# A change to a kernel

A Trainium2 kernel in raw Bass. Each change is traced through the code before it is run; then its result is given, and at the end why.

## The inputs

From the reference program:

~~~python
kernel_name = 'mk_conv_preact_d4_conv_nchw64_r2_d1e8b8'
~~~

The reference program's inputs, by name, type and shape:

~~~text
x: float32 [32, 32, 32, 32]
L0_conv_Wg: float32 [32, 8]
L0_conv_bg: float32 [8]
L0_conv_Wexp: float32 [8, 32, 32, 3, 3]
L0_conv_bexp: float32 [8, 32]
L1_conv_w_route: float32 [4, 32]
L1_conv_b_route: float32 [4]
L1_conv_w_experts: float32 [4, 32, 32, 3, 3]
L2_conv_codebook: float32 [512, 32]
L3_conv_w_grid: float32 [18, 32]
L3_conv_b_grid: float32 [18]
L3_conv_w_conv: float32 [32, 32, 3, 3]
~~~

## The kernel

This version passes the check below. Parts that the changes do not touch are left out, as marked.

~~~python
from contextlib import ExitStack
import numpy as np
import concourse.bass as bass
from concourse import mybir
ALU = mybir.AluOpType
ACT = mybir.ActivationFunctionType
AX = mybir.AxisListType
F32 = mybir.dt.float32
U32 = mybir.dt.uint32
BF16 = mybir.dt.bfloat16
F16 = mybir.dt.float16
B, C, H, W = 32, 32, 32, 32
PIX = H * W
IMG = 4
GROUPS = B // IMG
P = IMG * C
PS = 8
NV = H // PS + 1
PATCHES = NV * NV
WIN = PS + 2
G0 = NV * PS + 2
WROW = WIN * WIN
CUT = PS * WIN
E0 = 8
HALF = 4
ROWN = NV * PS * PS
E1 = 4
G1 = W + 2
TAPS = 9
CODES = 512
CCH = CODES // 128
TILES = PIX // 128
CORN = 4
CHUNKS = -(-(W + 1) * G1 // 128)
TROWS = CHUNKS * 128
XP3 = TROWS + G1 + 2
ROW = TAPS * CORN * C
TC = TAPS * C
EPS = 1e-5
RING = 8
GROUP_TILES = 32
WHOLE = float(3 << 22)
PARTS = 3
INPUTS = ["x", "Wg", "bg", "Wexp", "bexp", "w_route", "b_route", "w_mix", "codebook", "codebook_t",
          "w_grid", "b_grid", "w_conv", "ident", "pick_expert", "sum_experts", "same_image",
          "code_iota", "first_rank", "grid"]
def build(nc, A):
    ctx = ExitStack()
    with ctx:
        def sb(name, shape, dt=F32):
            return ctx.enter_context(nc.sbuf_tensor(name, shape, dt))
        def bank(name):
            return ctx.enter_context(nc.psum_tensor(name, [128, 512], F32))
        def sem(name):
            return ctx.enter_context(nc.semaphore(name))
        ident = sb("ident_sb", [128, 128])
# ... lines 57 to 61 left out
        grid = sb("grid_sb", [128, 2, TILES * TAPS])
# ... lines 63 to 69 left out
        cb2 = sb("cb2", [128, CODES])
# ... lines 71 to 73 left out
        wgrid = sb("wgrid", [128, IMG * 2 * TAPS])
        bgrid = sb("bgrid", [128, 2 * TAPS])
        wc = sb("wc", [128, 3, C])
        xres = sb("xres", [128, PIX])
        xfin = sb("xfin", [128, 2, PIX])
        stats = sb("stats", [128, 2, 6])
        mv = sb("mv", [128, 2])
# ... lines 81 to 84 left out
        arena = sb("arena", [128, IMG * PATCHES * CUT])
        xs0 = arena[0:3 * C, :].rearrange("p (i n s) -> p i n s", i=IMG, s=CUT)
        cells = arena[:, 0:IMG * TROWS].rearrange("p (i n q c) -> p i n q c", i=IMG, q=CORN, c=C)
        cbsq = xfin[0:C, 1, 0:CODES]
        iota_f = xfin[:, 0, 0:CODES]
        codes_rest = xfin[:, 0, CODES:CODES + CCH * C]
        qx = arena[:, 0:PIX].rearrange("p (t c) -> p t c", c=128)
# ... lines 92 to 109 left out
        xs2 = sb("xs2", [128, IMG, 128])
# ... lines 111 to 113 left out
        top = sb("top", [128, 2, 8])
        code = sb("code", [128, 2, 8], U32)
        q2 = sb("q2", [128, PIX])
        xp3 = sb("xp3", [128, XP3])
        pos = sb("pos", [128, 2, IMG, TILES * TAPS])
        cell = sb("cell", [128, 2, IMG, TILES * TAPS])
        over = sb("over", [128, 2, IMG, TILES * TAPS])
        idx = sb("idx_sb", [128, 2, IMG, TILES, TAPS], U32)
        wq = sb("wq", [128, 2, IMG, TILES, TAPS * CORN])
        ring = sb("ring", [128, RING, ROW])
        pair = sb("pair", [128, TAPS, 2, C])
        samp = sb("samp", [128, 2, TC])
        samp_t = sb("samp_t", [128, 3, 128])
        fin = sb("fin", [128, PIX])
        P0, P1, P2, P3, P4, P5, PT, PO = [bank(f"bank{n}") for n in range(8)]
        PP = [P0, P1, P2, P3, P4]
        SCORES = [P0, P1, P3, P5]
        CELLS = [P2, P3, P4]
        win_dram = nc.dram_tensor("windows", [IMG, C * PATCHES, WROW], F32).ap()
        sum_dram = nc.dram_tensor("window_means", [IMG, C * PATCHES], F32).ap()
        y_dram = nc.dram_tensor("y_patches", [IMG, C * PATCHES, PS * PS], F32).ap()
        table = [[nc.dram_tensor(f"cells_{h}_{i}", [TROWS, CORN * C], F32).ap() for i in range(IMG)] for h in range(2)]
        loaded = sem("loaded")
        loaded_later = sem("loaded_later")
        zeroed = sem("zeroed")
        sq_ready = sem("sq_ready")
# ... lines 140 to 175 left out
        score_done = sem("score_done")
        onehot_ready = sem("onehot_ready")
# ... lines 178 to 186 left out
        cells_sb = sem("cells_sb")
        tabled = [sem(f"tabled{i}") for i in range(IMG)]
        idx_ready = sem("idx_ready")
        consumed = sem("consumed")
        gathered = [sem(f"gathered{t}") for t in range(RING)]
        samp_ready = sem("samp_ready")
        samp_turned = sem("samp_turned")
# ... lines 194 to 199 left out
        SLOTS = {"windows": (0, 1), "route": (1, 3), "conv1": (10, 13), "scores": (13, 14), "norm3": (16, 18),
                 "rest": (18, GROUP_TILES)}
        ROW_SLOTS = {0: {1: 3}, 1: {1: 4}, 2: {1: 5}, 3: {0: 6, 2: 7}, 4: {1: 8}}
        Y_SLOT = 9
        SCORE_SLOTS = {2: 14, 5: 15}
        @block.sync
        def _(sp):
            for dst, src in (
                (ident[:], A["ident"]), (pick[:], A["pick_expert"]), (sume[:], A["sum_experts"]),
                (same[:], A["same_image"]), (rank[:], A["first_rank"]), (grid[:], A["grid"]),
                (w0[:], A["Wexp"]), (bexp[:], A["bexp"]), (bg[:], A["bg"].partition_broadcast(PATCHES)),
            ):
                sp.dma_start(dst, src).then_inc(loaded, 16)
            sp.wait_ge(zeroed, 1)
            for i in range(IMG):
                r = slice(C * i, C * (i + 1))
                sp.dma_start(wg[r, E0 * i:E0 * (i + 1)], A["Wg"]).then_inc(loaded, 16)
            for i in range(IMG):
                r = slice(C * i, C * (i + 1))
                sp.dma_start(wgrid[r, 2 * TAPS * i:2 * TAPS * (i + 1)], A["w_grid"]).then_inc(loaded, 16)
            def store(b, i):
                if b < 0:
                    return
                sp.wait_ge(fin_ready, IMG * b + i + 1)
                sp.dma_start(A["out"][P * b + C * i:P * b + C * (i + 1), :],
                             fin[C * i:C * (i + 1), :]).then_inc(stored[i], 16)
            def front(g):
                sp.wait_ge(wsum_ready, g + 1)
                sp.dma_start(sum_dram.rearrange("i (c n) -> (i c) n", c=C), wsum[:]).then_inc(wsum_out, 16)
                sp.wait_ge(wsum_out, 16 * (g + 1))
                sp.dma_start(feat[:].rearrange("n (i c) -> n i c", i=IMG),
                             sum_dram.rearrange("i (n c) -> n i c", c=C)).then_inc(feat_loaded, 16)
                sp.wait_ge(win_ready, g + 1)
                if g > 0:
                    sp.wait_ge(xs0_loaded, 16 * 3 * IMG * g)
                for i in range(IMG):
                    sp.dma_start(win_dram[i].rearrange("(c n) s -> c (n s)", c=C),
                                 win[C * i:C * (i + 1)].rearrange("p n s -> p (n s)")).then_inc(win_out[i], 16)
                if g > 0:
                    for i in range(IMG):
                        sp.wait_ge(tabled[i], 16 * g)
                for i in range(IMG):
                    sp.wait_ge(win_out[i], 16 * (g + 1))
                    for dy in range(3):
                        sp.dma_start(xs0[C * dy:C * (dy + 1), i, :, :],
                                     win_dram[i].rearrange("(p c) s -> c p s", c=C)[:, :, dy * WIN:dy * WIN + CUT]
                                     ).then_inc(xs0_loaded, 16)
                most = (NV - 1) * NV
                full = most * C // PATCHES
                for part, (rows, n0, n1, c0, c1) in enumerate(
                        ((NV - 1, 0, most, 0, full), (NV, most, PATCHES, full, C))):
                    sp.wait_ge(yc_done, NV * g + rows)
                    if part == 0 and g > 0:
                        sp.wait_ge(y_in, 16 * 2 * IMG * g)
                    for i in range(IMG):
                        sp.dma_start(y_dram[i].rearrange("(p c) s -> c p s", c=C)[:, n0:n1],
                                     yc[C * i:C * (i + 1), PS * PS * n0:PS * PS * n1].rearrange(
                                         "c (p s) -> c p s", s=PS * PS)).then_inc(y_out[i], 16)
                    for i in range(IMG):
                        sp.wait_ge(y_out[i], 16 * (2 * g + part + 1))
                        sp.dma_start(yb[C * i + c0:C * i + c1, :],
                                     y_dram[i].rearrange("(c n) s -> c (n s)", c=C)[c0:c1]).then_inc(y_in, 16)
                sp.wait_ge(cells_sb, CHUNKS * (g + 1))
                for i in range(IMG):
                    sp.dma_start(table[g % 2][i].rearrange("(n p) c -> p n c", p=128),
                                 cells[:, i].rearrange("p n q c -> p n (q c)")).then_inc(tabled[i], 16)
                for i in range(IMG):
                    store(g - 1, i)
            for g in range(GROUPS):
                front(g)
            for i in range(IMG):
                store(GROUPS - 1, i)
            for i in range(IMG):
                sp.wait_ge(stored[i], 16 * GROUPS)
        @block.gpsimd
        def _(pool):
# ... lines 276 to 288 left out
            for g in range(GROUPS):
                for n in range(GROUP_TILES):
                    i, t = divmod(n, TILES)
                    if t == 0:
                        pool.wait_ge(idx_ready, 2 * g + min(i, 1) + 1)
                        pool.wait_ge(tabled[i], 16 * (g + 1))
                    full = GROUP_TILES * g + n - RING + 1
                    if full > 0:
                        pool.wait_ge(consumed, full)
                    for k in range(TAPS):
                        pool.indirect_dma_start(
                            ring[:, n % RING, CORN * C * k:CORN * C * (k + 1)], None, table[g % 2][i],
                            bass.IndirectOffsetOnAxis(ap=idx[:, g % 2, i, t, k:k + 1], axis=0),
                        ).then_inc(gathered[n % RING], 16)
        @block.scalar
        def _(act):
            def load_x(g):
                if g == GROUPS:
                    return
                if g > 0:
                    act.wait_ge(x3_ready, g)
                act.dma_start(xres[:], A["x"][P * g:P * (g + 1), :]).then_inc(x_loaded, 16)
            def root(g, n):
                act.wait_ge(var_ready, 4 * g + n + 1)
                act.activation(sd[:], ve[:], ACT.Sqrt).then_inc(sd_ready, 1)
            def copy_result(b, n):
                N = GROUP_TILES * b + n
                i, t = divmod(n, TILES)
                r = slice(C * i, C * (i + 1))
                if t == 0 and b > 0:
                    act.wait_ge(stored[i], 16 * b)
                act.wait_ge(conv3_done, N + 1)
                act.copy(fin[r, 128 * t:128 * (t + 1)], PO[r, 0:128]).then_inc(result_sb, 1)
            def copy_samples(b, n):
                N = GROUP_TILES * b + n
                act.wait_ge(samp_turned, N + 1)
                if N > 0:
                    act.wait_ge(conv3_done, N)
                act.copy(samp_t[:, 0:2, :], PT[:, 0:256].rearrange("p (r n) -> p r n", r=2)).then_inc(samp_sb, 1)
                act.copy(samp_t[0:C, 2, :], PT[0:C, 256:384]).then_inc(samp_sb, 1)
            def tiles(b, first, end):
                if b < 0:
                    return
                for n in range(first, end):
                    if n > 0:
                        copy_result(b, n - 1)
                    copy_samples(b, n)
                if end == GROUP_TILES:
                    copy_result(b, end - 1)
            def front(g):
                b = g - 1
# ... lines 340 to 344 left out
                def relu(v, i):
                    n = IMG * (NV * g + v) + i
                    for h in range(2):
                        act.wait_ge(conv0_done, 2 * n + h + 1)
                        act.activation(ex0[:, i, h, :], PP[2 * (i % 2) + h][:, 0:ROWN], ACT.Relu,
                                       bias=bexp[:, h:h + 1]).then_inc(relu_done, 1)
                def sums(v):
                    act.wait_ge(sum0_done, NV * g + v + 1)
                    if v == 0:
                        for i in range(IMG):
                            act.wait_ge(win_out[i], 16 * (g + 1))
                    act.copy(yc[:, v * ROWN:(v + 1) * ROWN], P4[:, 0:ROWN]).then_inc(yc_done, 1)
# ... lines 357 to 373 left out
                def stage(t, i):
                    n = IMG * (TILES * g + t) + i
                    if n >= IMG:
                        act.wait_ge(score_done, n - IMG + 1)
                    act.copy(xs2[0:C, i, :], xn2[C * i:C * (i + 1), 128 * t:128 * (t + 1)]).then_inc(staged2, 1)
                def turn(t, i):
                    n = IMG * (TILES * g + t) + i
                    act.wait_ge(turned, n + 1)
                    if n >= 2:
                        act.wait_ge(q_done, n - 1)
                    act.copy(onehot_t[:, i % 2, :], P2[:, :]).then_inc(turned_sb, 1)
                def codes_out(t):
                    act.wait_ge(q_done, IMG * (TILES * g + t + 1))
                    act.copy(qx[:, t, :], P4[:, 0:128]).then_inc(qx_ready, 1)
# ... lines 388 to 410 left out
                             ).then_inc(cells_sb, 1)
                load_x(g + 1)
                tiles(b, *SLOTS["norm3"])
                tiles(b, *SLOTS["rest"])
            load_x(0)
            for g in range(GROUPS):
                front(g)
            tiles(GROUPS - 1, 0, GROUP_TILES)
        @block.vector
        def _(dve):
            def norm(g, n, src, dst):
                for h in range(2):
                    dve.bn_stats(stats[:, h, :], src[:, h * 512:(h + 1) * 512])
                dve.drain()
                dve.bn_aggr(mv[:], stats[:])
                dve.drain()
                dve.tensor_scalar(ve[:], mv[:, 1:2], EPS, None, ALU.add).then_inc(var_ready, 1)
                dve.wait_ge(sd_ready, 4 * g + n + 1)
                dve.reciprocal(nr[:, 0:1], sd[:])
# ... lines 430 to 443 left out
            def prepare():
# ... lines 445 to 455 left out
                for k in range(PARTS):
                    dve.tensor_copy(codes_b[:, k, :], codes[:] if k == 0 else codes_rest)
                    dve.drain()
                    if k < PARTS - 1:
                        dve.tensor_tensor(codes_rest, codes[:] if k == 0 else codes_rest, codes_b[:, k, :],
                                          ALU.subtract)
                        dve.drain()
                dve.tensor_tensor(cbsq, cb2[0:C, :], cb2[0:C, :], ALU.mult).then_inc(sq_ready, 1)
                dve.wait_ge(norms_ready, 1)
                dve.tensor_copy(cb2[C:C + 1, :], P5[C:C + 1, :])
                dve.tensor_scalar(cb2[0:C, :], cb2[0:C, :], 2.0, None, ALU.mult)
            def samples(b, n):
                N = GROUP_TILES * b + n
                i, t = divmod(n, TILES)
                s = n % RING
                dve.wait_ge(gathered[s], 16 * TAPS * (N // RING + 1))
                q = ring[:, s, :].rearrange("p (n c) -> p n c", c=C)
                w = wq[:, b % 2, i, t, :].unsqueeze(2)
                dve.tensor_tensor(q, q, w.broadcast_to([128, TAPS * CORN, C]), ALU.mult)
                dve.drain()
                q = ring[:, s, :].rearrange("p (k y n) -> p k y n", k=TAPS, y=2)
                dve.tensor_tensor(pair[:].rearrange("p k x c -> p k (x c)"), q[:, :, 0], q[:, :, 1], ALU.add
                                  ).then_inc(consumed, 1)
                dve.drain()
                if N >= 2:
                    dve.wait_ge(samp_turned, N - 1)
                dve.tensor_tensor(samp[:, n % 2, :].rearrange("p (k c) -> p k c", c=C), pair[:, :, 0], pair[:, :, 1],
                                  ALU.add).then_inc(samp_ready, 1)
            def add_x(b, i):
                dve.wait_ge(result_sb, GROUP_TILES * b + TILES * (i + 1))
                r = slice(C * i, C * (i + 1))
                dve.tensor_tensor(fin[r, :], fin[r, :], xfin[r, b % 2, :], ALU.add).then_inc(fin_ready, 1)
            def tiles(b, first, end):
                if b < 0:
                    return
                for n in range(first, end):
                    samples(b, n)
                    if n % TILES == 1 and n > TILES:
                        add_x(b, n // TILES - 1)
                if end == GROUP_TILES:
                    add_x(b, IMG - 1)
            def front(g):
# ... lines 498 to 528 left out
                def per_image(t):
                    return t.unsqueeze(2).broadcast_to([PATCHES, IMG, E0])
# ... lines 531 to 553 left out
                def gate(v, i):
                    n = IMG * (NV * g + v) + i
                    dve.wait_ge(relu_done, 2 * (n + 1))
                    e = ex0[:, i].rearrange("p h (n s) -> p h n s", s=PS * PS)
                    r = rtb[:, 2 * i:2 * i + 2, NV * v:NV * (v + 1)].unsqueeze(3)
                    dve.tensor_tensor(e, e, r.broadcast_to([128, 2, NV, PS * PS]), ALU.mult).then_inc(gated, 1)
# ... lines 560 to 596 left out
                for h in range(2):
                    dve.wait_ge(conv1_done, 2 * g + h + 1)
                    x = xres[:, 512 * h:512 * (h + 1)]
                    dve.tensor_tensor(x, x, PP[1 + h][:, :], ALU.add).then_inc(x2_ready, 1)
                dve.drain()
                if g > 0:
# ... lines 603 to 605 left out
                def pair_of_units(t, i):
                    n = IMG * (TILES * g + t) + i
                    for j in range(2):
                        dve.wait_ge(score_done, n + j + 1)
                        dve.max(top[:, j, :], SCORES[i + j][:, :])
                    dve.drain()
                    for j in range(2):
                        dve.max_index(code[:, j, :], top[:, j, :], SCORES[i + j][:, :])
                    dve.drain()
                    for j in range(2):
                        if n + j >= 2:
                            dve.wait_ge(turned, n + j - 1)
                        dve.tensor_scalar(onehot[:, j, :], iota[:], code[:, j, 0:1], None, ALU.is_equal
                                          ).then_inc(onehot_ready, 1)
                for t in range(TILES):
                    pair_of_units(t, 0)
# ... lines 622 to 640 left out
                def cells_of(i, j):
                    ht = TILES // 2
                    for h in range(2):
                        for a in range(2):
                            src = PP[h][:, 0:ht * IMG * 2 * TAPS].rearrange(
                                "p (t i k a) -> p a i t k", t=ht, i=IMG, a=2)[:, a, i:j]
                            dst = pos[:, a, i:j].rearrange("p i (t k) -> p i t k", k=TAPS)[:, :, ht * h:ht * (h + 1), :]
                            at = grid[:, a].rearrange("p (t k) -> p t k", k=TAPS)[:, ht * h:ht * (h + 1)].unsqueeze(1)
                            dve.tensor_tensor(dst, src, at.broadcast_to([128, j - i, ht, TAPS]), ALU.add)
                    dve.drain()
                    p, f, o = pos[:, :, i:j], cell[:, :, i:j], over[:, :, i:j]
                    dve.tensor_scalar(p, p, (W - 1) / 2, (W - 1) / 2 + 1, ALU.mult, ALU.add)
                    dve.drain()
                    dve.tensor_scalar(p, p, 0.0, float(W + 1), ALU.max, ALU.min)
                    dve.drain()
                    dve.tensor_scalar(f, p, float(W), WHOLE, ALU.min, ALU.add)
                    dve.drain()
                    dve.scalar_tensor_tensor(out=o, in0=f, scalar=WHOLE, in1=p, op0=ALU.subtract, op1=ALU.is_gt)
                    dve.drain()
                    dve.scalar_tensor_tensor(out=f, in0=f, scalar=WHOLE, in1=o, op0=ALU.subtract, op1=ALU.subtract)
                    dve.drain()
                    dve.scalar_tensor_tensor(out=idx[:, g % 2, i:j].rearrange("p i t k -> p i (t k)"),
                                             in0=cell[:, 1, i:j], scalar=float(G1), in1=cell[:, 0, i:j],
                                             op0=ALU.mult, op1=ALU.add).then_inc(idx_ready, 1)
                cells_of(0, 1)
                cells_of(1, IMG)
                dve.tensor_tensor(pos[:], pos[:], cell[:], ALU.subtract)
                dve.drain()
                dve.tensor_scalar(over[:], pos[:], -1.0, 1.0, ALU.mult, ALU.add)
                dve.drain()
                for q in range(CORN):
                    wy = (pos if q // 2 else over)[:, 1].rearrange("p i n -> p (i n)")
                    wx = (pos if q % 2 else over)[:, 0].rearrange("p i n -> p (i n)")
                    dve.tensor_tensor(wq[:, g % 2].rearrange("p i t (k q) -> p (i t k) q", q=CORN)[:, :, q], wx, wy,
                                      ALU.mult)
                dve.drain()
                tiles(b, *SLOTS["rest"])
# ... lines 678 to 681 left out
        def _(pe):
            def convolve(b, n):
                N = GROUP_TILES * b + n
                i = n // TILES
                pe.wait_ge(samp_sb, 2 * (N + 1))
                if N > 0:
                    pe.wait_ge(result_sb, N)
                for r in range(3):
                    k = min(128, TC - 128 * r)
                    m = pe.matmul(PO[C * i:C * (i + 1), 0:128], wc[0:k, r, :], samp_t[0:k, r, :],
                                  start=(r == 0), stop=(r == 2))
                m.then_inc(conv3_done, 1)
            def turn_samples(b, n):
                N = GROUP_TILES * b + n
                pe.wait_ge(samp_ready, N + 1)
                for r in range(3):
                    k = min(128, TC - 128 * r)
                    m = pe.transpose(PT[0:k, 128 * r:128 * (r + 1)], samp[:, n % 2, 128 * r:128 * r + k], ident[:])
                m.then_inc(samp_turned, 1)
            def tiles(b, first, end):
                if b < 0:
                    return
                for n in range(first, end):
                    if n > 0:
                        convolve(b, n - 1)
                    turn_samples(b, n)
                if end == GROUP_TILES:
                    convolve(b, end - 1)
            def front(g):
                b = g - 1
                tiles(b, *SLOTS["windows"])
                pe.wait_ge(feat_loaded, 16 * (g + 1))
                if g == 0:
                    pe.wait_ge(loaded, LOADS)
                pe.transpose(P0[:, 128:128 + PATCHES], feat[:], ident[0:PATCHES, 0:PATCHES]).then_inc(feat_turned, 1)
                pe.wait_ge(feat_sb, g + 1)
                pe.matmul(P0[0:PATCHES, 0:IMG * E0], feat_t[:], wg[:], start=True, stop=True).then_inc(logit_ready, 1)
                pe.wait_ge(route_ready, 2 * g + 1)
                pe.transpose(P0[0:IMG * E0, 64:64 + PATCHES], lg[:, 5].rearrange("p i e -> p (i e)"),
# ... lines 721 to 733 left out
                def conv(v, i):
                    n = IMG * (NV * g + v) + i
                    if n >= 2:
                        pe.wait_ge(relu_done, 2 * (n - 1))
                    for h in range(2):
                        for dx in range(3):
                            a = xs0[:, i, NV * v:NV * (v + 1), dx:CUT]
                            a = bass.AP(a.tensor, a.offset, [a.ap[0], [CUT, NV], [WIN, PS], [1, PS]])
                            m = pe.matmul(PP[2 * (i % 2) + h][:, 0:ROWN], w0[:, dx, h, :], a,
                                          start=(dx == 0), stop=(dx == 2))
                        m.then_inc(conv0_done, 1)
                def add_up(v):
                    pe.wait_ge(gated, IMG * (NV * g + v + 1))
                    if NV * g + v > 0:
                        pe.wait_ge(yc_done, NV * g + v)
                    for h in range(2):
                        for i in range(IMG):
                            m = pe.matmul(P4[C * i:C * (i + 1), 0:ROWN], sume[:], ex0[:, i, h, :],
                                          start=(h == 0), stop=(h == 1))
                    m.then_inc(sum0_done, 1)
# ... lines 754 to 779 left out
                def scores(t, i):
                    n = IMG * (TILES * g + t) + i
                    pe.wait_ge(staged2, n + 1)
                    if n >= IMG:
                        pe.wait_ge(onehot_ready, n - IMG + 1)
                    pe.matmul(SCORES[i][:, :], xs2[:, i, :], cb2[:], start=True, stop=True).then_inc(score_done, 1)
                def turn(t, i):
                    n = IMG * (TILES * g + t) + i
                    pe.wait_ge(onehot_ready, n + 1)
                    if n > 0:
                        pe.wait_ge(turned_sb, n)
                    for c in range(CCH):
                        m = pe.matmul(P2[:, 128 * c:128 * (c + 1)], onehot[:, i % 2, 128 * c:128 * (c + 1)],
                                      ident_b[:], start=True, stop=True)
                    m.then_inc(turned, 1)
                def pick_code(t, i):
                    n = IMG * (TILES * g + t) + i
                    pe.wait_ge(turned_sb, n + 1)
                    if i == 0 and TILES * g + t > 0:
                        pe.wait_ge(qx_ready, TILES * g + t)
                    for c in range(CCH):
                        for k in range(PARTS):
                            m = pe.matmul(P4[:, C * i:C * (i + 1)], onehot_t[:, i % 2, 128 * c:128 * (c + 1)],
                                          codes_b[:, k, C * c:C * (c + 1)],
                                          start=(c == 0 and k == 0), stop=(c == CCH - 1 and k == PARTS - 1))
                    m.then_inc(q_done, 1)
# ... lines 806 to 813 left out
                        tiles(b, SCORE_SLOTS[t - 1], SCORE_SLOTS[t - 1] + 1)
                for t in range(TILES):
                    if t == 0:
                        pe.wait_ge(qx_ready, TILES * g + 4)
                    if t == 4:
                        for i in range(IMG):
                            if i < IMG - 1:
                                turn(TILES - 1, i + 1)
                            pick_code(TILES - 1, i)
                        pe.wait_ge(qx_ready, TILES * (g + 1))
# ... lines 824 to 838 left out
                        m = pe.transpose(CELLS[k % 3][:, 128 * q:128 * (q + 1)], xp3[:, at:at + 128], ident[:])
                    m.then_inc(cells_t, 1)
                tiles(b, *SLOTS["norm3"])
                tiles(b, *SLOTS["rest"])
            for g in range(GROUPS):
                front(g)
            tiles(GROUPS - 1, 0, GROUP_TILES)
LOADS = 16 * (9 + 2 * IMG)
LOADS_LATER = 16 * (2 * IMG + 5 + 3)
def constants():
    f = np.float32
    pick = np.zeros((IMG * E0, 2 * IMG, 128), f)
    for i in range(IMG):
        for e in range(E0):
            pick[i * E0 + e, 2 * i + e // HALF, (e % HALF) * C:(e % HALF + 1) * C] = 1
    grid = np.zeros((128, 2, TILES, TAPS), f)
    base = np.linspace(-1.0, 1.0, W, dtype=f)
    koff = np.linspace(-2 / (W - 1), 2 / (W - 1), 3, dtype=f)
    for t in range(TILES):
        for p in range(128):
            y, x = divmod(128 * t + p, W)
            for k in range(TAPS):
                grid[p, 0, t, k] = base[x] + koff[k % 3]
                grid[p, 1, t, k] = base[y] + koff[k // 3]
    return {
        "ident": np.eye(128, dtype=f),
        "pick_expert": pick,
        "sum_experts": np.tile(np.eye(C, dtype=f), (HALF, 1)),
        "same_image": np.kron(np.eye(IMG, dtype=f), np.ones((C, C), f)),
        "code_iota": np.tile(np.arange(CODES, dtype=f), (128, 1)),
        "first_rank": np.tile(np.arange(E0, 0, -1, dtype=f), (PATCHES, IMG, 1)),
        "grid": grid.reshape(128, 2, TILES * TAPS),
    }
def kernel(**inputs):
    import concourse.bacc as bacc
    from concourse.bass_utils import run_bass_kernel_spmd
    a = {k: np.asarray(v) for k, v in inputs.items()}
    arrays = {
        "x": a["x"].reshape(B * C, PIX),
        "Wg": a["L0_conv_Wg"],
        "bg": np.broadcast_to(a["L0_conv_bg"], (IMG, E0)),
        "Wexp": a["L0_conv_Wexp"].transpose(3, 2, 4, 0, 1).reshape(3 * C, 3, 2, HALF * C),
        "bexp": a["L0_conv_bexp"].reshape(2, HALF * C).T,
        "w_route": a["L1_conv_w_route"].T,
        "b_route": a["L1_conv_b_route"],
        "w_mix": a["L1_conv_w_experts"].transpose(2, 0, 3, 4, 1).reshape(C, E1, TC),
        "codebook": a["L2_conv_codebook"],
        "codebook_t": a["L2_conv_codebook"].T,
        "w_grid": a["L3_conv_w_grid"].T,
        "b_grid": a["L3_conv_b_grid"],
        "w_conv": a["L3_conv_w_conv"].transpose(2, 3, 1, 0).reshape(TC, C),
    }
    arrays.update(constants())
    arrays = {f"in_{k}": np.ascontiguousarray(v) for k, v in arrays.items()}
    nc = bacc.Bacc("TRN2", target_bir_lowering=False, num_devices=1)
    aps = {k: nc.dram_tensor(f"in_{k}", arrays[f"in_{k}"].shape, mybir.dt.from_np(arrays[f"in_{k}"].dtype),
                             kind="ExternalInput").ap() for k in INPUTS}
    aps["out"] = nc.dram_tensor("out", (B * C, PIX), F32, kind="ExternalOutput").ap()
    build(nc, aps)
    r = run_bass_kernel_spmd(nc, [arrays], core_ids=[0])
    return r.results[0]["out"].reshape(B, C, H, W)
~~~

## The check

Each version is built for the chip and then run in the instruction-level simulator with its race detector on. The run must end, and the outputs must be finite and agree with the reference within bounds. A version can fail by a data race, a semaphore race, a deadlock, NaN or inf, wrong values, a read of memory that it has not written, or a refusal by the build. The simulator fills memory that was never written with NaN and refuses most reads of bytes that still belong to an earlier tile. The race detector takes semaphore waits and drains, with what follows from them, as order. Queue order serves between TensorE's matmuls and transposes, except in the row-tile case below; on another engine it does not order a compute instruction's write after an earlier compute instruction's read, whatever the distance. It also counts as data races, when nothing orders them, two engines on one PSUM bank and 32-partition quadrant, reads included; two matmuls from different row tiles of one tiling mode into one bank and quadrant; and two Pool instructions in which different Q7 cores both read or both write the same 16 partitions, the cores being counted from each operand's start partition. A wait on an engine's compute instruction covers its earlier compute instructions. Most reads of SBUF or PSUM bytes last written under another tensor's name are refused, padding included.

## Change 1, to the kernel above

~~~diff
--- before.py
+++ after.py
@@ -27,6 +27,15 @@
 E1 = 4
 G1 = W + 2
 TAPS = 9
+DENSE = 3
+GT = TAPS - DENSE
+BLK = 4
+NBLK = W // BLK
+XB = 4
+KC = NBLK // XB
+XW = BLK + 1
+UNIT = 4
+ZR = NBLK * DENSE
 CODES = 512
 CCH = CODES // 128
 TILES = PIX // 128
@@ -34,16 +43,17 @@
 CHUNKS = -(-(W + 1) * G1 // 128)
 TROWS = CHUNKS * 128
 XP3 = TROWS + G1 + 2
-ROW = TAPS * CORN * C
+ROW = GT * CORN * C
 TC = TAPS * C
 EPS = 1e-5
 RING = 8
 GROUP_TILES = 32
 WHOLE = float(3 << 22)
+FAR = 1000.0
 PARTS = 3
 INPUTS = ["x", "Wg", "bg", "Wexp", "bexp", "w_route", "b_route", "w_mix", "codebook", "codebook_t",
           "w_grid", "b_grid", "w_conv", "ident", "pick_expert", "sum_experts", "same_image",
-          "code_iota", "first_rank", "grid"]
+          "code_iota", "first_rank", "grid", "row_at", "column_at", "block_at"]
 def build(nc, A):
     ctx = ExitStack()
     with ctx:
@@ -74,6 +84,9 @@
         wgrid = sb("wgrid", [128, IMG * 2 * TAPS])
         bgrid = sb("bgrid", [128, 2 * TAPS])
         wc = sb("wc", [128, 3, C])
+        row_at = sb("row_at_sb", [128, 1])
+        column_at = sb("column_at_sb", [128, XW])
+        block_at = sb("block_at_sb", [128, NBLK])
         xres = sb("xres", [128, PIX])
         xfin = sb("xfin", [128, 2, PIX])
         stats = sb("stats", [128, 2, 6])
@@ -85,6 +98,8 @@
         arena = sb("arena", [128, IMG * PATCHES * CUT])
         xs0 = arena[0:3 * C, :].rearrange("p (i n s) -> p i n s", i=IMG, s=CUT)
         cells = arena[:, 0:IMG * TROWS].rearrange("p (i n q c) -> p i n q c", i=IMG, q=CORN, c=C)
+        z = arena[:, IMG * TROWS:IMG * TROWS + TILES * IMG * ZR].rearrange("p (t i b d) -> p t i b d", t=TILES, i=IMG, b=NBLK)
+        zrow = arena[0:IMG * ZR, IMG * TROWS + TILES * IMG * ZR:IMG * TROWS + TILES * IMG * ZR + PIX]
         cbsq = xfin[0:C, 1, 0:CODES]
         iota_f = xfin[:, 0, 0:CODES]
         codes_rest = xfin[:, 0, CODES:CODES + CCH * C]
@@ -119,13 +134,19 @@
         cell = sb("cell", [128, 2, IMG, TILES * TAPS])
         over = sb("over", [128, 2, IMG, TILES * TAPS])
         idx = sb("idx_sb", [128, 2, IMG, TILES, TAPS], U32)
-        wq = sb("wq", [128, 2, IMG, TILES, TAPS * CORN])
+        wq = sb("wq", [128, 2, IMG, TILES, GT * CORN])
+        blk = sb("blk", [128, 2, IMG, TILES, DENSE])
+        near = sb("near", [128, 2, IMG, TILES, DENSE, XW])
+        tent = sb("tent", [128, 2, KC, DENSE, 128 * UNIT])
+        picture = sb("picture", [128, 2, KC, XW * C])
+        strip = sb("strip", [128, DENSE, XW, C])
         ring = sb("ring", [128, RING, ROW])
-        pair = sb("pair", [128, TAPS, 2, C])
+        pair = sb("pair", [128, GT, 2, C])
         samp = sb("samp", [128, 2, TC])
         samp_t = sb("samp_t", [128, 3, 128])
         fin = sb("fin", [128, PIX])
-        P0, P1, P2, P3, P4, P5, PT, PO = [bank(f"bank{n}") for n in range(8)]
+        P0, P1, P2, P3, P4, P5, PS8, PT = [bank(f"bank{n}") for n in range(8)]
+        PO = PT[:, 384:512]
         PP = [P0, P1, P2, P3, P4]
         SCORES = [P0, P1, P3, P5]
         CELLS = [P2, P3, P4]
@@ -133,6 +154,9 @@
         sum_dram = nc.dram_tensor("window_means", [IMG, C * PATCHES], F32).ap()
         y_dram = nc.dram_tensor("y_patches", [IMG, C * PATCHES, PS * PS], F32).ap()
         table = [[nc.dram_tensor(f"cells_{h}_{i}", [TROWS, CORN * C], F32).ap() for i in range(IMG)] for h in range(2)]
+        flat_dram = [[nc.dram_tensor(f"flat_{h}_{i}", [TROWS, C], F32).ap() for i in range(IMG)] for h in range(2)]
+        z_dram = [[nc.dram_tensor(f"z_rows_{h}_{i}", [TILES // UNIT, ZR, 128 * UNIT], F32).ap() for i in range(IMG)]
+                  for h in range(2)]
         loaded = sem("loaded")
         loaded_later = sem("loaded_later")
         zeroed = sem("zeroed")
@@ -187,6 +211,15 @@
         cells_sb = sem("cells_sb")
         tabled = [sem(f"tabled{i}") for i in range(IMG)]
         idx_ready = sem("idx_ready")
+        flat_out = [sem(f"flat_out{i}") for i in range(IMG)]
+        rows_ready = sem("rows_ready")
+        rows_turned = sem("rows_turned")
+        rows_sb = sem("rows_sb")
+        rows_out = [sem(f"rows_out{i}") for i in range(IMG)]
+        tent_loaded = [sem(f"tent_loaded{u}") for u in range(2)]
+        picture_loaded = [sem(f"picture_loaded{u}") for u in range(2)]
+        tent_ready = sem("tent_ready")
+        strip_done = sem("strip_done")
         consumed = sem("consumed")
         gathered = [sem(f"gathered{t}") for t in range(RING)]
         samp_ready = sem("samp_ready")
@@ -208,6 +241,8 @@
                 (ident[:], A["ident"]), (pick[:], A["pick_expert"]), (sume[:], A["sum_experts"]),
                 (same[:], A["same_image"]), (rank[:], A["first_rank"]), (grid[:], A["grid"]),
                 (w0[:], A["Wexp"]), (bexp[:], A["bexp"]), (bg[:], A["bg"].partition_broadcast(PATCHES)),
+                (row_at[:], A["row_at"]), (column_at[:], A["column_at"].partition_broadcast(128)),
+                (block_at[:], A["block_at"].partition_broadcast(128)),
             ):
                 sp.dma_start(dst, src).then_inc(loaded, 16)
             sp.wait_ge(zeroed, 1)
@@ -238,6 +273,8 @@
                 if g > 0:
                     for i in range(IMG):
                         sp.wait_ge(tabled[i], 16 * g)
+                        sp.wait_ge(flat_out[i], 16 * g)
+                        sp.wait_ge(rows_out[i], 16 * g)
                 for i in range(IMG):
                     sp.wait_ge(win_out[i], 16 * (g + 1))
                     for dy in range(3):
@@ -263,6 +300,14 @@
                 for i in range(IMG):
                     sp.dma_start(table[g % 2][i].rearrange("(n p) c -> p n c", p=128),
                                  cells[:, i].rearrange("p n q c -> p n (q c)")).then_inc(tabled[i], 16)
+                for i in range(IMG):
+                    sp.dma_start(flat_dram[g % 2][i].rearrange("(n p) c -> p n c", p=128),
+                                 cells[:, i, :, 0, :]).then_inc(flat_out[i], 16)
+                sp.wait_ge(rows_sb, 2 * (g + 1))
+                for i in range(IMG):
+                    sp.dma_start(z_dram[g % 2][i].rearrange("h r n -> r h n"),
+                                 zrow[ZR * i:ZR * (i + 1), :].rearrange("r (h n) -> r h n", h=TILES // UNIT)
+                                 ).then_inc(rows_out[i], 16)
                 for i in range(IMG):
                     store(g - 1, i)
             for g in range(GROUPS):
@@ -295,7 +340,7 @@
                     full = GROUP_TILES * g + n - RING + 1
                     if full > 0:
                         pool.wait_ge(consumed, full)
-                    for k in range(TAPS):
+                    for k in range(GT):
                         pool.indirect_dma_start(
                             ring[:, n % RING, CORN * C * k:CORN * C * (k + 1)], None, table[g % 2][i],
                             bass.IndirectOffsetOnAxis(ap=idx[:, g % 2, i, t, k:k + 1], axis=0),
@@ -326,13 +371,61 @@
                     act.wait_ge(conv3_done, N)
                 act.copy(samp_t[:, 0:2, :], PT[:, 0:256].rearrange("p (r n) -> p r n", r=2)).then_inc(samp_sb, 1)
                 act.copy(samp_t[0:C, 2, :], PT[0:C, 256:384]).then_inc(samp_sb, 1)
+            def load_tent(U):
+                u = U % 2
+                b, r = divmod(U, GROUP_TILES // UNIT)
+                if b >= GROUPS:
+                    return
+                i, h = divmod(r, TILES // UNIT)
+                if r < 2:
+                    for j in range(IMG):
+                        act.wait_ge(rows_out[j], 16 * (b + 1))
+                if U >= 2:
+                    act.wait_ge(strip_done, UNIT * (U - 1))
+                src = z_dram[b % 2][i][h]
+                src = bass.AP(src.tensor, src.offset, [[128 * UNIT * ZR // XB, XB], [0, H],
+                                                       [1, 128 * UNIT * ZR // XB]])
+                act.dma_start(tent[:, u].rearrange("p c d n -> p (c d n)"), src).then_inc(tent_loaded[u], 16)
+            def load_picture(J):
+                b, i = divmod(J, IMG)
+                if b >= GROUPS:
+                    return
+                if i < 2:
+                    for j in range(IMG):
+                        act.wait_ge(flat_out[j], 16 * (b + 1))
+                if J >= 2:
+                    act.wait_ge(strip_done, TILES * (J - 1))
+                src = flat_dram[b % 2][i]
+                for q in range(XB):
+                    at = src.offset + C * (G1 + 1 + BLK * q)
+                    act.dma_start(picture[H * q:H * (q + 1), J % 2],
+                                  bass.AP(src.tensor, at, [[G1 * C, H], [XB * BLK * C, KC], [1, XW * C]])
+                                  ).then_inc(picture_loaded[J % 2], 16)
+            def make_tent(U):
+                if U >= GROUPS * GROUP_TILES // UNIT:
+                    return
+                act.wait_ge(tent_loaded[U % 2], 16 * (U // 2 + 1))
+                for c in range(KC):
+                    w = tent[:, U % 2, c].rearrange("p d n -> p (d n)")
+                    act.activation(w, w, ACT.Abs, bias=row_at[:, 0:1])
+                act.drain()
+                for c in range(KC):
+                    w = tent[:, U % 2, c].rearrange("p d n -> p (d n)")
+                    act.activation(w, w, ACT.Relu, bias=1.0, scale=-1.0).then_inc(tent_ready, 1)
             def tiles(b, first, end):
                 if b < 0:
                     return
                 for n in range(first, end):
+                    N = GROUP_TILES * b + n
                     if n > 0:
                         copy_result(b, n - 1)
+                    if N % UNIT == UNIT - 1:
+                        load_tent((N + 1) // UNIT + 1)
+                    if N % TILES == TILES - 1:
+                        load_picture((N + 1) // TILES + 1)
                     copy_samples(b, n)
+                    if N % UNIT == 1:
+                        make_tent(N // UNIT + 1)
                 if end == GROUP_TILES:
                     copy_result(b, end - 1)
             def front(g):
@@ -411,7 +504,15 @@
                              ).then_inc(cells_sb, 1)
                 load_x(g + 1)
                 tiles(b, *SLOTS["norm3"])
+                for h in range(2):
+                    act.wait_ge(rows_turned, 2 * g + h + 1)
+                    act.copy(zrow[:, 512 * h:512 * (h + 1)], PP[h][0:IMG * ZR, :]).then_inc(rows_sb, 1)
                 tiles(b, *SLOTS["rest"])
+                if g == 0:
+                    for n in range(2):
+                        load_tent(n)
+                        load_picture(n)
+                    make_tent(0)
             load_x(0)
             for g in range(GROUPS):
                 front(g)
@@ -468,19 +569,25 @@
                 N = GROUP_TILES * b + n
                 i, t = divmod(n, TILES)
                 s = n % RING
-                dve.wait_ge(gathered[s], 16 * TAPS * (N // RING + 1))
+                dve.wait_ge(gathered[s], 16 * GT * (N // RING + 1))
                 q = ring[:, s, :].rearrange("p (n c) -> p n c", c=C)
                 w = wq[:, b % 2, i, t, :].unsqueeze(2)
-                dve.tensor_tensor(q, q, w.broadcast_to([128, TAPS * CORN, C]), ALU.mult)
-                dve.drain()
-                q = ring[:, s, :].rearrange("p (k y n) -> p k y n", k=TAPS, y=2)
+                dve.tensor_tensor(q, q, w.broadcast_to([128, GT * CORN, C]), ALU.mult)
+                dve.wait_ge(strip_done, N + 1)
+                w = near[:, b % 2, i, t].rearrange("p d x -> p (d x)").unsqueeze(2)
+                dve.tensor_tensor(strip[:].rearrange("p d x c -> p (d x) c"),
+                                  PS8[:, 0:DENSE * XW * C].rearrange("p (n c) -> p n c", c=C),
+                                  w.broadcast_to([128, DENSE * XW, C]), ALU.mult)
+                dve.drain()
+                q = ring[:, s, :].rearrange("p (k y n) -> p k y n", k=GT, y=2)
                 dve.tensor_tensor(pair[:].rearrange("p k x c -> p k (x c)"), q[:, :, 0], q[:, :, 1], ALU.add
                                   ).then_inc(consumed, 1)
-                dve.drain()
                 if N >= 2:
                     dve.wait_ge(samp_turned, N - 1)
-                dve.tensor_tensor(samp[:, n % 2, :].rearrange("p (k c) -> p k c", c=C), pair[:, :, 0], pair[:, :, 1],
-                                  ALU.add).then_inc(samp_ready, 1)
+                y = samp[:, n % 2, :].rearrange("p (k c) -> p k c", c=C)
+                dve.tensor_reduce(y[:, GT:TAPS], strip[:].rearrange("p d x c -> p d c x"), AX.X, ALU.add)
+                dve.drain()
+                dve.tensor_tensor(y[:, 0:GT], pair[:, :, 0], pair[:, :, 1], ALU.add).then_inc(samp_ready, 1)
             def add_x(b, i):
                 dve.wait_ge(result_sb, GROUP_TILES * b + TILES * (i + 1))
                 r = slice(C * i, C * (i + 1))
@@ -662,16 +769,50 @@
                     dve.scalar_tensor_tensor(out=idx[:, g % 2, i:j].rearrange("p i t k -> p i (t k)"),
                                              in0=cell[:, 1, i:j], scalar=float(G1), in1=cell[:, 0, i:j],
                                              op0=ALU.mult, op1=ALU.add).then_inc(idx_ready, 1)
+                def dense_taps():
+                    p = pos[:].rearrange("p a i (t k) -> p a i t k", k=TAPS)[:, :, :, :, GT:TAPS]
+                    px, py = p[:, 0], p[:, 1]
+                    u = blk[:, 0]
+                    dve.tensor_scalar(u, px, 1.0 / BLK, -(0.5 + 1.0 / BLK), ALU.mult, ALU.add)
+                    dve.drain()
+                    dve.tensor_scalar(u, u, 0.0, float(NBLK - 1), ALU.max, ALU.min)
+                    dve.drain()
+                    dve.tensor_scalar(u, u, WHOLE, None, ALU.add)
+                    dve.drain()
+                    dve.tensor_scalar(u, u, WHOLE, None, ALU.subtract)
+                    dve.drain()
+                    dve.scalar_tensor_tensor(out=blk[:, 1], in0=u, scalar=-float(BLK), in1=px, op0=ALU.mult, op1=ALU.add)
+                    for i in range(IMG):
+                        dve.tensor_tensor(z[:, :, i], u[:, i].unsqueeze(2).broadcast_to([128, TILES, NBLK, DENSE]),
+                                          block_at[:].unsqueeze(1).unsqueeze(3).broadcast_to([128, TILES, NBLK, DENSE]),
+                                          ALU.not_equal)
+                    dve.drain()
+                    for i in range(IMG):
+                        m = dve.scalar_tensor_tensor(
+                            out=z[:, :, i], in0=z[:, :, i], scalar=FAR,
+                            in1=py[:, i].unsqueeze(2).broadcast_to([128, TILES, NBLK, DENSE]),
+                            op0=ALU.mult, op1=ALU.add)
+                    m.then_inc(rows_ready, 1)
+                    e = near[:, g % 2].rearrange("p i t d x -> p (i t d) x")
+                    v = blk[:, 1].rearrange("p i t d -> p (i t d)").unsqueeze(2)
+                    n = IMG * TILES * DENSE
+                    dve.tensor_tensor(e, v.broadcast_to([128, n, XW]),
+                                      column_at[:].unsqueeze(1).broadcast_to([128, n, XW]), ALU.subtract)
+                    dve.drain()
+                    dve.tensor_scalar(e, e, 0.0, -1.0, ALU.abs_max, ALU.mult)
+                    dve.drain()
+                    dve.tensor_scalar(e, e, 1.0, 0.0, ALU.add, ALU.max)
                 cells_of(0, 1)
                 cells_of(1, IMG)
+                dense_taps()
                 dve.tensor_tensor(pos[:], pos[:], cell[:], ALU.subtract)
                 dve.drain()
                 dve.tensor_scalar(over[:], pos[:], -1.0, 1.0, ALU.mult, ALU.add)
                 dve.drain()
                 for q in range(CORN):
-                    wy = (pos if q // 2 else over)[:, 1].rearrange("p i n -> p (i n)")
-                    wx = (pos if q % 2 else over)[:, 0].rearrange("p i n -> p (i n)")
-                    dve.tensor_tensor(wq[:, g % 2].rearrange("p i t (k q) -> p (i t k) q", q=CORN)[:, :, q], wx, wy,
+                    wy = (pos if q // 2 else over)[:, 1].rearrange("p i (t k) -> p (i t) k", k=TAPS)[:, :, 0:GT]
+                    wx = (pos if q % 2 else over)[:, 0].rearrange("p i (t k) -> p (i t) k", k=TAPS)[:, :, 0:GT]
+                    dve.tensor_tensor(wq[:, g % 2].rearrange("p i t (k q) -> p (i t) k q", q=CORN)[:, :, :, q], wx, wy,
                                       ALU.mult)
                 dve.drain()
                 tiles(b, *SLOTS["rest"])
@@ -698,6 +839,18 @@
                     k = min(128, TC - 128 * r)
                     m = pe.transpose(PT[0:k, 128 * r:128 * (r + 1)], samp[:, n % 2, 128 * r:128 * r + k], ident[:])
                 m.then_inc(samp_turned, 1)
+            def strips(N):
+                if N >= GROUPS * GROUP_TILES:
+                    return
+                U, J = N // UNIT, N // TILES
+                pe.wait_ge(tent_ready, KC * (U + 1))
+                pe.wait_ge(picture_loaded[J % 2], 16 * XB * (J // 2 + 1))
+                at = slice(128 * (N % UNIT), 128 * (N % UNIT + 1))
+                for d in range(DENSE):
+                    for c in range(KC):
+                        m = pe.matmul(PS8[:, XW * C * d:XW * C * (d + 1)], tent[:, U % 2, c, d, at], picture[:, J % 2, c],
+                                      start=(c == 0), stop=(c == KC - 1))
+                m.then_inc(strip_done, 1)
             def tiles(b, first, end):
                 if b < 0:
                     return
@@ -705,6 +858,7 @@
                     if n > 0:
                         convolve(b, n - 1)
                     turn_samples(b, n)
+                    strips(GROUP_TILES * b + n + 1)
                 if end == GROUP_TILES:
                     convolve(b, end - 1)
             def front(g):
@@ -839,11 +993,19 @@
                         m = pe.transpose(CELLS[k % 3][:, 128 * q:128 * (q + 1)], xp3[:, at:at + 128], ident[:])
                     m.then_inc(cells_t, 1)
                 tiles(b, *SLOTS["norm3"])
+                pe.wait_ge(rows_ready, g + 1)
+                for t in range(TILES):
+                    m = pe.transpose(PP[t // 4][0:IMG * ZR, 128 * (t % 4):128 * (t % 4 + 1)],
+                                     z[:, t].rearrange("p i b d -> p (i b d)"), ident[:])
+                    if t % 4 == 3:
+                        m.then_inc(rows_turned, 1)
                 tiles(b, *SLOTS["rest"])
+                if g == 0:
+                    strips(0)
             for g in range(GROUPS):
                 front(g)
             tiles(GROUPS - 1, 0, GROUP_TILES)
-LOADS = 16 * (9 + 2 * IMG)
+LOADS = 16 * (12 + 2 * IMG)
 LOADS_LATER = 16 * (2 * IMG + 5 + 3)
 def constants():
     f = np.float32
@@ -868,6 +1030,9 @@
         "code_iota": np.tile(np.arange(CODES, dtype=f), (128, 1)),
         "first_rank": np.tile(np.arange(E0, 0, -1, dtype=f), (PATCHES, IMG, 1)),
         "grid": grid.reshape(128, 2, TILES * TAPS),
+        "row_at": -(np.arange(128, dtype=f).reshape(128, 1) % 32 + 1),
+        "column_at": np.arange(1, XW + 1, dtype=f),
+        "block_at": np.arange(NBLK, dtype=f).reshape(KC, XB).T.reshape(-1),
     }
 def kernel(**inputs):
     import concourse.bacc as bacc
~~~

### Trace

1. The diff, in order.
 - Constants: `DENSE = 3`, `GT = 6`, `ROW` falls to 768, and `FAR`, `ZR = 24` and `KC = 2` are new.
 - SBUF: `row_at`, `column_at`, `block_at`, `blk`, `near`, `tent`, `picture`, `strip`, and `z`/`zrow` inside `arena`; `wq`, `ring` and `pair` shrink.
 - PSUM: bank 6 becomes `PS8`, bank 7 becomes `PT`, and `PO = PT[:, 384:512]`.
 - DRAM: `flat_dram`, `z_dram`. New semaphores run from `flat_out` to `strip_done`.
 - SP: three more loads, two more stores per image, and more waits before the `xs0` load.
 - Pool: 6 gathers per tile.
 - ACT: `load_tent`, `load_picture`, `make_tent`, and the copy of rows into `zrow`.
 - DVE: `samples` rewritten, `dense_taps` new, `wq` over 6 taps.
 - PE: `strips`, and row transposes into `PP[0]` and `PP[1]`.
 - `LOADS` becomes 16*(12+8).

2. Arena. It has 4*25*80 = 8000 columns. `CHUNKS` = ceil(1122/128) = 9 and `TROWS` = 1152, so `cells` takes 0..4607. `z` takes 8*4*24 = 768 columns, 4608..5375, and `zrow` 5376..6399 on 96 partitions. All fit. The next group's `xs0` load overwrites them; SP first waits `rows_out[i], 16*g` and `flat_out[i], 16*g`. `rows_out` follows `rows_sb`, which follows `rows_turned`, so the readers of `z` are done. Closed. The SBUF total cannot be formed from the printed lines: additions of about 33.7 KB stand against about 16.1 KB saved.

3. Row transposes. Does PE write `P0`/`P1` while DVE still reads them in `cells_of`? PE waits `rows_ready, g + 1`, which DVE raises after `cells_of(1, IMG)`. ACT reads on `rows_turned` 2g+1 and 2g+2. For h = 0, PE is by then writing bank 1, a different bank. The next use of P0 follows `feat_loaded`, issued by SP after its `rows_sb` wait of the previous group. Ordered.

4. Tent shapes and values. The source AP is `[3072,4],[0,32],[1,3072]`; the destination is 128 partitions by 2*3*512 = 3072. `block_at` lists blocks 0,4,1,5,2,6,3,7, so partition group q holds blocks q and q+4. `picture` loads columns from `BLK * q` with step 16 for c, which matches. `row_at` is -(p%32+1), and the flat offset starts at row 1, column 1, which matches too. `bias=row_at` is one column; `bias=1.0` is an immediate in the source, and the Trainium skill says immediates are allowed for the bias.

5. Deadlock on the new waits. At N=3 ACT calls `load_tent(2)`, waiting `strip_done` 4; `strips(3)` follows `turn_samples(2)`, which needs nothing from `copy_samples(3)`. At N=5 `make_tent(2)` runs, and `strips(8)` after `turn_samples(7)` needs it. At N=27 `load_tent(8)` waits `rows_out` 32; tile 27 lies in "rest", after ACT's row copy of g=1, so SP can proceed. At N=23 `load_picture(4)` waits `flat_out` 32 and `strip_done` 24, both supplied without tile 23's copy. For the final U, `b >= GROUPS` returns. No cycle.

6. `PS8`. The three regions are 160 columns each, 480 of 512. `strips(N+1)` overwrites after `turn_samples(N)` waited `samp_ready` N+1, and DVE's read of strip N precedes that increment. DVE waits `strip_done` N+1 before reading. Each accumulation (c = 0, 1) finishes before the next `start`, so clearing the bank's bits costs nothing.

7. DVE `samples`. The removed drain stood between `pair` written and `pair` read; the drain after `tensor_reduce` now covers it. `strip` is written before the first drain and reduced after it. The rewrite of `strip` for N+1 comes after the drain following the reduce. The `pair` read by the last add is separated from its next write by the next tile's first drain. `dense_taps` drains between its dependent ops, and `pos` is rewritten after those drains. Sound.

8. Bank 7. `PT` and `PO` were two banks and are now one. Who touches it? PE: transposes to columns 0..383 and `convolve` to 384..511. ACT: `copy_samples` and `copy_result`. The PE order in `tiles` is `convolve(b, n - 1)`, `turn_samples(b, n)`, `strips(n + 1)`.
 Does `copy_samples(n)` meet a PE write? It runs after `samp_turned` n+1. PE's next write to bank 7 is `convolve(n)`, which waits `samp_sb` 2(n+1). That pair closes.

9. Does `copy_result(n-1)` meet `turn_samples(n)`? For n=1: PE issues `convolve(0)`, raising `conv3_done` to 1. ACT then runs `act.copy(fin[r, 0:128], PO[r, 0:128])`, reading bank 7, partitions 0..31. PE next has `pe.wait_ge(samp_ready, 2)` and transposes into `PT[0:128, 0:128]`, `PT[0:128, 128:256]` and `PT[0:32, 256:384]`, the same bank and quadrant 0. The only PE wait on that ACT read is `pe.wait_ge(result_sb, N)` in the next `convolve(1)`, which comes after these transposes.

10. Could `samp_ready` 2 imply `result_sb` 1 through another engine? DVE `samples(1)` waits `gathered[1]` (Pool), `strip_done` 2 and its own drains; `samp_turned` only for N >= 2. `strips(1)` is issued after `turn_samples(0)`, before `convolve(0)`, and needs `tent_ready` 2 from `make_tent(0)`, which ACT ran earlier. None comes after `copy_result(0)`.
 Middle trip, n=13 (image 1, t=5): DVE needs `strip_done` N+1; its tent, U=3, was made by `make_tent(3)` after `copy_samples(9)`, which covers results only up to tile 8. `copy_result(12)` reads partitions 32..63 and `turn_samples(13)` writes all four quadrants. `add_x` waits `result_sb` only for finished images, so it does not cover this tile. Last trip, n=31: the same pattern, `copy_result(30)` against `turn_samples(31)`.

11. The Trainium skill's PSUM page says two engines on one bank and quadrant collide even at disjoint columns, reads included, and that the guard must be by bank and quadrant, not by address. Semaphores order the matmul before the ACT read, but not the ACT read before the transposes.

12. Weighing. Partly left out: front, norm, prepare; none of the hidden lines sits inside PE `tiles`, `convolve` or `turn_samples`, ACT `copy_result` or DVE `samples`. Steps 2 to 7 closed. The unsummed SBUF total leaves a small chance of a refusal by the build. The fault met first should be the unordered pair on bank 7, already present at tile 1, and the forecast is a PSUM bank data race between ACT's `copy_result` and PE's `turn_samples`.

Verdict before the run: it fails with a data race (chance of passing: 5 in 100).

### Result

The version was refused by the build.

~~~text
AssertionError: scalar_tensor_tensor: in1 lowers to [[576, 128], [9, 8], [0, 8], [1, 3]], which has 3 free dimensions of more than one element; the compiler back end takes at most two besides the partition dimension (contiguous dimensions merge: slice or rearrange the operand so that they do, or issue one scalar_tensor_tensor per outer index) (the compiler back end: "ScalarTensorTensor instruction requires 2D or 3D inputs")
  line 520, in build: @block.vector
  line 820, in _: front(g)
  line 807, in front: dense_taps()
  line 791, in dense_taps: m = dve.scalar_tensor_tensor(
~~~

## Trying a fix

The message concerns `in1` of the `scalar_tensor_tensor` in `dense_taps`. `pos` has 2*4*72 = 576 elements per partition, hence `[576, 128]`. `py[:, i]` steps 9 over 8 tiles and 1 over 3 taps; `unsqueeze(2)` with `broadcast_to` puts `[0, 8]` between them. Step 0 keeps these dimensions from merging, so three remain where two are allowed. The change added that call; the other new one, into `blk[:, 1]`, merges image and tile to `[9, 32], [1, 3]`. A repair that keeps `scalar_tensor_tensor` must drop one dimension: one call per image and tile leaves `[0, 8], [1, 3]` and a contiguous output of 24. The refusal hides the pair of step 9, so here `turn_samples` is also to wait for `result_sb`; in this layout no bank is free, as all eight are taken and `PS8` has 32 columns spare.

~~~diff
--- before.py
+++ after.py
@@ -789,8 +789,9 @@
                     dve.drain()
                     for i in range(IMG):
-                        m = dve.scalar_tensor_tensor(
-                            out=z[:, :, i], in0=z[:, :, i], scalar=FAR,
-                            in1=py[:, i].unsqueeze(2).broadcast_to([128, TILES, NBLK, DENSE]),
-                            op0=ALU.mult, op1=ALU.add)
+                        for t in range(TILES):
+                            m = dve.scalar_tensor_tensor(
+                                out=z[:, t, i], in0=z[:, t, i], scalar=FAR,
+                                in1=py[:, i, t].unsqueeze(1).broadcast_to([128, NBLK, DENSE]),
+                                op0=ALU.mult, op1=ALU.add)
                     m.then_inc(rows_ready, 1)
                     e = near[:, g % 2].rearrange("p i t d x -> p (i t d) x")
@@ -836,4 +837,6 @@
                 N = GROUP_TILES * b + n
                 pe.wait_ge(samp_ready, N + 1)
+                if N > 0:
+                    pe.wait_ge(result_sb, N)
                 for r in range(3):
                     k = min(128, TC - 128 * r)
~~~

Each of the 32 calls has two free dimensions at most, and the last still raises `rows_ready` for all. `copy_result` of tile N-1 raises `result_sb` to N, so its read of bank 7 now precedes the transposes of tile N. ACT makes that copy before `copy_samples(N)`, so the printed order holds no cycle. The left-out slots of ACT likely line up with those of PE; a deadlock there, or a later refusal in the blocks not yet built, is the remaining risk. Chance of passing: 73 in 100.

The patched version was refused by the build.

~~~text
DOES NOT COMPILE: (TensorScalarPtr: I-11043)Source Kernel "kernel:"File "kernel.py",line 803 [INTERNAL_ERROR] [NCC_IXCG864] ISA check failed
 6# 0x0000558AD036D59B in bin/walrus_driver
[cut]
~~~

### A second try, on top of the first

The first fault is gone: the earlier refusal of `in1` no longer appears, and another build refusal that it hid now shows. The first patch added one line above `dense_taps`' end, so line 803 is line 802 of the failing version; counting from 791, that is `dve.tensor_scalar(e, e, 0.0, -1.0, ALU.abs_max, ALU.mult)`, a line the change added. The message, cut after its frames, says only that the ISA check failed and names no field. The shapes and immediates resemble those of the next `tensor_scalar`; what is peculiar is `ALU.abs_max`, used nowhere else printed, so that operation is likely refused. A repair must supply the same value, -|e|, from other operations: min(-1.0 * e, e) is exactly that, and one `scalar_tensor_tensor` gives it in place.

~~~diff
--- before.py
+++ after.py
@@ -801,5 +801,5 @@
                                       column_at[:].unsqueeze(1).broadcast_to([128, n, XW]), ALU.subtract)
                     dve.drain()
-                    dve.tensor_scalar(e, e, 0.0, -1.0, ALU.abs_max, ALU.mult)
+                    dve.scalar_tensor_tensor(out=e, in0=e, scalar=-1.0, in1=e, op0=ALU.mult, op1=ALU.min)
                     dve.drain()
                     dve.tensor_scalar(e, e, 1.0, 0.0, ALU.add, ALU.max)
~~~

`ALU.mult` already opens such calls and `ALU.min` already serves in `tensor_scalar`. Operand `e` is 96*5 = 480 contiguous elements, so it merges to one free dimension, and both inputs start in one quadrant. The drains on either side stay. The build traced every block, but the run itself is still untried: the new wait on `result_sb` against left-out slots, and a later code-generation refusal, remain as risks smaller than the likelihood of success. Chance of passing: 76 in 100.

The patched version passed the check.

The patched version passed, though not on a chip. The last run changed one line, so it confirms the place of the ISA refusal; whether `ALU.abs_max` alone or its pairing is refused stays untested. The patch cures both refusals. The wait on `result_sb` was not tested alone; it gives up overlapping `copy_result` with the next transposes. The forecasts guessed at left-out slots.

## Why change 1 failed

The deciding rule stands in the build's first refusal: `scalar_tensor_tensor` takes at most two free dimensions besides the partition dimension, counted after contiguous ones merge. Before the change its operands in `cells_of` kept to that: `cell[:, :, i:j]` merges image, tile and tap and keeps only the axis apart. `tensor_tensor` took the broadcast of `u` with three.

The second refusal gives no rule in words. One line was replaced and the build went through, so `tensor_scalar` with `ALU.abs_max` followed by `ALU.mult` was not accepted there. No printed line of the earlier kernel uses that operation.

A further fault needs no refusal to show it: two engines may not be on one PSUM bank and quadrant at once, reads included. Before the change `PT` and `PO` were two banks, so `copy_result` could run beside `turn_samples` without a wait. No run showed this race, as the wait was added before a version was simulated.

On a chip. The build refuses this version, so no program exists and nothing reaches a chip.

The trace in hindsight. Step 7 went wrong. It passed over `dense_taps` with "`dense_taps` drains between its dependent ops" and ended "Sound", checking order only. It never asked whether an access pattern that `tensor_tensor` takes is one that `scalar_tensor_tensor` takes, nor whether each operation, `ALU.abs_max` among them, is accepted by the instruction that carries it. The step also never set the new instruction beside the two-dimensional `px` operand a few lines earlier.

Step 12 left room for a refusal only through SBUF space; operand shapes and operations were not considered, so the forecast named a data race where the build stopped first.

Steps 9 to 11 named another fault, `copy_result(n-1)` against `turn_samples(n)` on the shared bank 7. On the printed lines the reasoning holds, and the Trainium skill's PSUM page forbids such a pair. The patched version orders the pair with a wait on `result_sb` in `turn_samples`.

To carry over. When a change adds a `scalar_tensor_tensor`, lower each operand, broadcast or not, to step and count pairs, merge what is contiguous, and check that at most two free dimensions of more than one element remain; a neighbouring `tensor_tensor` over the same shape does not show that it is legal. Treat an operation that the kernel has not used before as a separate risk of refusal.
